# A change to a kernel

A Trainium2 kernel in raw Bass. Each change is traced through the code before it is run; then its result is given, and at the end why.

## The inputs

From the reference program:

~~~python
kernel_name = 'mk_flamingo_gated_d2_seqx_r8_19c38b'
~~~

The reference program's inputs, by name, type and shape:

~~~text
x: float32 [8, 128, 512]
ctx_4096: float32 [8, 128, 512]
mask_1x1xSxS2_ff0: float32 [1, 1, 128, 128]
g_xattn: float32 [2]
g_ffn: float32 [2]
L0_xattn_q_proj_w: float32 [4096, 512]
L0_xattn_k_proj_w: float32 [1024, 512]
L0_xattn_v_proj_w: float32 [1024, 512]
L0_xattn_o_proj_w: float32 [512, 4096]
L0_xattn_q_norm_w: float32 [128]
L0_xattn_k_norm_w: float32 [128]
L0_ffn_up: float32 [16, 32, 128]
L0_ffn_down: float32 [16, 128, 32]
L0_ffn_perm: int32 [512]
L1_xattn_Wt: float32 [128, 128]
L1_xattn_Wp: float32 [128, 128]
L1_xattn_Wg: float32 [128, 128]
L1_xattn_Wz: float32 [128, 16]
L1_xattn_gn_w: float32 [128]
L1_xattn_gn_b: float32 [128]
L1_ffn_gate_w: float32 [8, 512]
L1_ffn_gate_b: float32 [8]
L1_ffn_expert_w: float32 [8, 512, 512]
L1_ffn_expert_b: float32 [8, 512]
~~~

## The kernel

This version passes the check below. Parts that the changes do not touch are left out, as marked.

~~~python
from contextlib import ExitStack
import concourse.bass as bass
from concourse.bass import IndirectOffsetOnAxis
from concourse import mybir
F32 = mybir.dt.float32
F32R = mybir.dt.float32r
I32 = mybir.dt.int32
ALU = mybir.AluOpType
ACT = mybir.ActivationFunctionType
LN_EXP_SET = "natural_log_exp_and_others"
AX_X = mybir.AxisListType.X
P = 128
B = 8
HB = B // 2
D = 512
KT = D // P
T = B * P
HG = 4
G = 8
UNITS = G * B
E = 8
FH = 16
FD = D // FH
HALF = 512
EPS = 1e-5
WARM = 10
# ... lines 27 to 32 stand in the diff
def per_block(col, n):
# ... lines 34 to 36 left out
def newton_rsqrt(eng, sem, count, half, seed, tmp, out, three_halves):
    eng.tensor_tensor(tmp, seed, seed, ALU.mult).then_inc(sem, 1)
    eng.wait_ge(sem, count + 1)
    eng.tensor_tensor(tmp, tmp, half, ALU.mult).then_inc(sem, 1)
    eng.wait_ge(sem, count + 2)
    eng.tensor_tensor(tmp, three_halves[:, 0:tmp.shape[1]], tmp, ALU.subtract).then_inc(sem, 1)
    eng.wait_ge(sem, count + 3)
    return eng.tensor_tensor(out, seed, tmp, ALU.mult)
def layernorm_stats(dve, s, b, step, count):
# ... lines 46 to 68 stand in the diff
    def __init__(self, nc, ctx):
        self.nc, self.ctx, self.sems = nc, ctx, []
    def sb(self, name, shape, dt=F32):
        return self.ctx.enter_context(self.nc.sbuf_tensor(name, shape, dt))
    def sem(self, name):
        self.sems.append(self.nc.alloc_semaphore(name))
        return self.sems[-1]
    def clear_sems(self, sems=None):
        self.nc.clear_and_free_semaphores(self.sems if sems is None else sems)
        self.nc.all_engine_barrier()
def project_kv(nc, d, s):
    with ExitStack() as ctx:
# ... lines 81 to 99 left out
        bn, mv = s.bn, s.mv
# ... lines 101 to 103 left out
        xrstd = m.sb("xrstd1", [P, B])
        first_ld = [m.sem(f"first_ld{kt}") for kt in range(KT)]
# ... lines 106 to 112 stand in the diff
        w_hi_done, w_lo_done = m.sem("kvw_hi_done"), m.sem("kvw_lo_done")
# ... lines 114 to 123 left out
        xval_done, xln_ln, xseed_done = m.sem("xval1_done"), m.sem("xln1_ln"), m.sem("xseed1_done")
# ... lines 125 to 128 left out
        xT_ps = s.ps[5:7]
# ... lines 130 to 135 left out
        def _(sp):
            for kt in range(KT):
                sp.dma_start(ctx_raw[:, kt, 0:HALF], d.ctxT[:, kt, 0:HALF]).then_inc(first_ld[kt], 16)
                sp.dma_start(w_raw[:, 0, kt, :], d.kv_w[0][:, kt, :]).then_inc(first_ld[kt], 16)
            sp.dma_start(ctx_raw[:, :, HALF:T], d.ctxT[:, :, HALF:T]).then_inc(ctx_ld, 16)
            for dst, src in ((s.ident[:, :], d.ident), (qw[:, :], d.qw), (kw[:, :], d.kw),
                             (s.gates[:, 0:2], d.g_xattn), (s.gates[:, 2:4], d.g_ffn)):
# ... lines 143 to 148 stand in the diff
                if n:
                    sp.wait_ge(w_lo_done, KT * (n - 1))
                    src, ld = (d.kv_w[n], w_ld[n % 2]) if n < 5 else (d.wo[0, :, :, :], wo_ld)
                    sp.dma_start(w_raw[:, n % 2, :, :], src).then_inc(ld, 16)
# ... lines 153 to 160 left out
                if i == 3 * B + 2:
                    for q in range(2):
                        sp.wait_ge(kT_stored[q], 16 * (NK // 2))
                        sp.wait_ge(v_stored[q], 16 * (B // 2))
# ... lines 165 to 178 stand in the diff
                act.wait_ge(first_ld[kt], 32)
                act.activation(ctx_hi[:, kt, 0:HALF], ctx_raw[:, kt, 0:HALF], ACT.Copy).then_inc(ctx_hi_done, 1)
            act.wait_ge(ctx_ld, 16)
            for kt in range(KT):
                act.activation(ctx_hi[:, kt, HALF:T], ctx_raw[:, kt, HALF:T], ACT.Copy).then_inc(ctx_hi_done, 1)
# ... lines 184 to 341 left out
def attention(nc, d, s, block):
    with ExitStack() as ctx:
# ... lines 344 to 346 left out
        mv, xln2 = s.mv, s.hid
# ... lines 348 to 377 left out
        x_step, xval_done = m.sem("x1_step"), s.xval2_done
# ... lines 379 to 381 left out
        q_done, q_scaled = m.sem("q_done"), m.sem("q_scaled")
# ... lines 383 to 389 left out
        pv_done, oT_hi_done, oT_lo_done = m.sem("pv_done"), m.sem("oT_hi_done"), m.sem("oT_lo_done")
# ... lines 391 to 397 stand in the diff
        qT_ps, s_ps, pT_ps, oT_ps = s.ps[4], s.ps[5], s.ps[6], s.ps[7]
        def run(eng, stages):
            def step(g, odd, b):
                for stage, ahead in stages:
                    u = 8 * g + b + ahead
                    if not isinstance(u, int) or 0 <= u < UNITS:
                        stage(u, (b + ahead) % B, g + (b + ahead) // B, (odd + (b + ahead) // B) % 2)
            for b in range(2, B):
                step(-1, 1, b)
            for b in range(B):
                step(0, 0, b)
            with eng.Fori(0, (G - 2) // 2) as r:
                for b in range(B):
                    step(2 * r + 1, 1, b)
                for b in range(B):
                    step(2 * r + 2, 0, b)
            for b in range(B):
                step(G - 1, 1, b)
            for b in range(4):
                step(G, 0, b)
        @block.sync
        def _(sp):
# ... lines 420 to 438 left out
                sp.wait_ge(s.v_stored[q], 16 * B)
# ... lines 440 to 445 stand in the diff
            def oT_split(u, b, g, odd):
                act.wait_ge(pv_done, u + 1)
                reached(act, o_done, u)
                act.activation(oT_hi[:, :], oT_ps[:, :], ACT.Copy).then_inc(oT_hi_done, 1)
            def exps(u, b, g, odd):
# ... lines 451 to 456 left out
            def qT_copy(u, b, g, odd):
# ... lines 458 to 460 left out
            def pT_split(u, b, g, odd):
# ... lines 462 to 496 left out
            def seed_ln2(u, b, g, odd):
                if after(u, b, g, HB - 1):
                    act.wait_ge(xval_done, 1)
# ... lines 500 to 502 left out
            def copy_xT(u, b, g, odd):
                if after(u, b, g, HB - 1):
                    for n in (0, 1):
# ... lines 506 to 512 stand in the diff
            def v_split(u, b, g, odd):
# ... lines 514 to 559 left out
        def _(dve):
# ... lines 561 to 589 left out
            def pT_split(u, b, g, odd):
# ... lines 591 to 593 left out
            def accumulate(u, b, g, odd):
                dve.wait_ge(o_done, u + 1)
                reached(dve, acc_done, u)
                dve.scalar_tensor_tensor(out=s.x[:, b, :], in0=o_ps[b % 2][:, :], scalar=s.tgates[:, 0:1],
                                         in1=s.x[:, b, :], op0=ALU.mult, op1=ALU.add).then_inc(acc_done, 1)
            def x_stats(u, b, g, odd):
                if isinstance(g, int) and g == G - 1:
# ... lines 601 to 607 stand in the diff
                        dve.wait_ge(xT_done, n + 1)
                        dve.tensor_copy(s.xT2[:, :, n * P:(n + 1) * P], blocks(xT_ps[n][:, :])).then_inc(xT_copied[0], 1)
            def normalise_ln2(u, b, g, odd):
                if after(u, b, g, HB - 1):
                    dve.wait_ge(xrstd_done, 1)
                    dve.wait_ge(q_done, 8 * G - 8)
                    dve.wait_ge(o_done, 8 * G - 8)
# ... lines 615 to 620 left out
        def _(pe):
            def scores(u, b, g, odd):
# ... lines 623 to 640 left out
            def q_transpose(u, b, g, odd):
# ... lines 642 to 647 left out
            def p_transpose(u, b, g, odd):
# ... lines 649 to 653 left out
                last.then_inc(pT_done, 1)
# ... lines 655 to 660 stand in the diff
                    oh, ol = oT_hi[:, h * P:(h + 1) * P], oT_lo[:, h * P:(h + 1) * P]
# ... lines 662 to 664 left out
                last.then_inc(o_done, 1)
            def values(u, b, g, odd):
# ... lines 667 to 673 left out
# ... lines 674 to 680 stand in the diff
                        pe.wait_ge(xln_done[n // 2], n % 2 + 1)
                        for kt in range(KT):
# ... lines 683 to 691 stand in the diff
        mv, xval, xseed, xtmp, xrstd = s.mv, s.xval, s.xseed, s.xtmp, s.xrstd
        xshift = m.sb("xshift2", [P, B])
        hid, xln2 = s.hid, s.hid
        xT, yU, xg, yT = s.xT2, s.yU, s.xg, s.yT
        mT = s.mT
# ... lines 697 to 701 left out
        row, att, yval = m.sb("att_row", [P, B]), m.sb("att", [P, B]), m.sb("yval", [P, B])
        yln, yseed, ytmp, yrstd = (m.sb(n, [P, B]) for n in ("yln", "yseed", "ytmp", "yrstd"))
# ... lines 704 to 717 stand in the diff
        col_step = m.sem("col_step")
        y_done, x_done, xval3_done = m.sem("y_done"), m.sem("x2_done"), m.sem("xval3_done")
        bn_done, mv_done = m.sem("bn3_done"), m.sem("mv3_done")
        xln3_ln, xseed3_done, xrstd3_done = m.sem("xln3_ln"), m.sem("xseed3_done"), m.sem("xrstd3_done")
        newton3, xshift3_done, xln3_done = m.sem("newton3"), m.sem("xshift3_done"), m.sem("xln3_done")
        p_done, row_done, att_done = m.sem("pp_done"), m.sem("row_done"), m.sem("att_done")
# ... lines 724 to 739 stand in the diff
                        sp.wait_ge(xT_copied[1 - pair], 2)
# ... lines 741 to 766 stand in the diff
            act.activation(xseed[:, H1], xtmp[:, H1], ACT.Exp, scale=-0.5).then_inc(xseed_done, 1)
            def normalise2(b):
                act.activation(xln2[:, b, :], s.x[:, b, :], ACT.Identity, bias=xshift[:, b:b + 1],
                               scale=xrstd[:, b:b + 1]).then_inc(xln_done[2], 1)
            def copy_xT(b):
# ... lines 772 to 819 stand in the diff
            act.wait_ge(yval_done, 1)
            act.activation(yln[:, :], yval[:, :], ACT.Ln, scale=2.0).then_inc(yln_done, 1)
            act.wait_ge(yln_done, 1)
            act.activation(yseed[:, :], yln[:, :], ACT.Exp, scale=-0.5).then_inc(yseed_done, 1)
        @block.gpsimd
        def _(pool):
            def scale_ctx(bs):
# ... lines 827 to 840 stand in the diff
            def add_ctx(bs):
                for b in bs:
                    pool.wait_ge(ctx_scaled, b + 1)
                    pool.wait_ge(xln3_done, b + 1)
                    pool.tensor_tensor(s.x[:, b, :], s.x[:, b, :], ctx_res[:, b, :], ALU.add).then_inc(res_done, 1)
            for c in range(2):
                pool.wait_ge(xT_stored[c], 32)
                for jt in range(KT):
# ... lines 849 to 869 stand in the diff
                dve.wait_ge(z_done, b + 1)
                dve.tensor_copy(s.z[:, b, :], z_ps[b][:, :]).then_inc(z_copied[0], 1)
            def normalise2(b):
                dve.tensor_scalar(xln2[:, b, :], s.x[:, b, :], mv[:, b, 0:1], xrstd[:, b:b + 1],
                                  ALU.subtract, ALU.mult).then_inc(xln_done[1], 1)
            def copy_xT(b):
# ... lines 876 to 882 stand in the diff
            dve.tensor_tensor(s.tw[:, :], s.gn_w[:, :], s.tgates[:, 1:2], ALU.mult).then_inc(col_step, 1)
            dve.tensor_tensor(s.tb[:, :], s.gn_b[:, :], s.tgates[:, 1:2], ALU.mult).then_inc(col_step, 1)
            dve.wait_ge(xseed_done, 2)
            newton_rsqrt(dve, newton, 3, xval[:, H1], xseed[:, H1], xtmp[:, H1], xrstd[:, H1], s.c15)\
                .then_inc(xrstd_done, 1)
            dve.wait_ge(xrstd_done, 2)
# ... lines 889 to 919 stand in the diff
# ... lines 920 to 923 left out
# ... lines 924 to 932 stand in the diff
# ... lines 933 to 940 left out
            dve.tensor_tensor(yval[:, :], att[:, :], att[:, :], ALU.mult).then_inc(att_step, 1)
            dve.wait_ge(att_step, 2)
            dve.wait_ge(gvar_copied, 1)
            dve.tensor_tensor(yval[:, :], yval[:, :], s.gvar[:, :], ALU.mult).then_inc(att_step, 1)
# ... lines 945 to 951 left out
        def _(pe):
            def z_product(b):
                pe.matmul(z_ps[b][:, :], mT[:, :], s.ctx_nat[:, b, :], start=True, stop=True).then_inc(z_done, 1)
            def g_product(b):
                reached(pe, g_copied, b - 1)
                pe.matmul(g_ps[b % 2][:, :], s.wgT[:, :], s.ctx_nat[:, b, :], start=True, stop=True).then_inc(g_done, 1)
            def transpose_y(b):
                pe.wait_ge(yU_ld[0 if b < HB else b // 2 - 1], 16)
                reached(pe, x_done, b - 2)
                for kt in range(KT):
                    last = pe.transpose(y_ps[b % 3][:, kt * P:(kt + 1) * P],
                                        yU[:, kt, b * P:(b + 1) * P], s.ident[:, :])
                last.then_inc(y_done, 1)
            def p_product(b):
                pe.wait_ge(xln3_done, b + 1)
                if b in (2, 3):
                    pe.wait_ge(x_done, b + 5)
# ... lines 969 to 982 stand in the diff
                for kt in range(KT):
                    last = pe.transpose(xT_ps[b % 4][:, kt * P:(kt + 1) * P], xln2[:, b, kt * P:(kt + 1) * P],
                                        s.ident[:, :])
# ... lines 986 to 1037 stand in the diff
                p_product(b)
            pe.wait_ge(row_done, B)
            pe.matmul(att_ps[:, 0:B], s.group_mean[:, :], row[:, :], start=True, stop=True).then_inc(att_done, 1)
def experts(nc, d, s):
    with ExitStack() as ctx:
        m = Mem(nc, ctx)
        xln = s.g
        mv, xval, xseed = s.mv, s.xval, m.sb("xseed4", [P, B])
        xtmp, xrstd, xshift = m.sb("xtmp4", [P, B]), m.sb("xrstd4", [P, B]), m.sb("xshift4", [P, B])
# ... lines 1047 to 1058 left out
        fuller, tiles = m.sb("fuller", [P, E, B]), m.sb("tiles", [P, E])
# ... lines 1060 to 1074 left out
        bn_done, mv_done = m.sem("bn4_done"), m.sem("mv4_done")
        x3_done, xval_done, xshift_done = m.sem("x3_done"), m.sem("xval4_done"), m.sem("xshift4_done")
# ... lines 1077 to 1082 left out
        pos_done, tile_done, scattered = m.sem("pos_done"), m.sem("tile_done"), m.sem("scattered")
# ... lines 1084 to 1090 left out
        gathered, x_done, stored = [m.sem(f"gathered{b}") for b in range(B)], m.sem("x4_done"), m.sem("stored")
        xT_ps, logit_ps, rank_ps, hotT_ps = [s.ps[i] for i in (0, 1, 4, 5)], s.ps[2], s.ps[3], s.ps[4:6]
# ... lines 1093 to 1096 left out
        def run(eng, stages):
            def step(r, j):
                for stage, ahead in stages:
                    t = 2 * r + j + ahead
                    if not isinstance(t, int) or 0 <= t < SORTED:
                        stage(t, (j + ahead) % 2, r + (j + ahead) // 2)
            rounds = SORTED // 2
            for j in range(2):
                step(-1, j)
            for j in range(2):
                step(0, j)
            with eng.Fori(1, rounds - 1) as r:
                for j in range(2):
                    step(r, j)
            for k in range(5):
                step(rounds - 1 + k // 2, k % 2)
# ... lines 1113 to 1191 left out
        def _(pool):
# ... lines 1193 to 1213 left out
            for b in range(B):
                pool.indirect_dma_start(out=y_tok[:, b, :], out_offset=None, in_=d.sorted_y_rows,
                                        in_offset=IndirectOffsetOnAxis(ap=pos_i[:, b:b + 1], axis=0))\
                    .then_inc(gathered[b], 16)
        @block.vector
        def _(dve):
            dve.memset(gate_w[:, :, :], 0.0).then_inc(gate_w_set, 1)
            dve.memset(ones[:, :], 1.0).then_inc(ones_set, 1)
# ... lines 1222 to 1233 stand in the diff
                                  ALU.subtract, ALU.mult).then_inc(xln_done[1], 1)
# ... lines 1235 to 1399 left out
def flamingo(nc, a, out):
    d = Names()
    d.x = a["x"].rearrange("b t n -> t b n")
    d.ctx = a["ctx"].rearrange("b t n -> t b n")
# ... lines 1404 to 1409 left out
    d.perm_col = a["perm_col"]
    d.up, d.down = a["up_l"], a["down_l"]
    d.wt, d.wzT, d.wgT, d.wpT = a["wt"], a["wzT"], a["wgT"], a["wpT"]
    d.group_mean, d.gn_w, d.gn_b = a["group_mean"], a["gn_w"], a["gn_b"]
# ... lines 1414 to 1416 left out
    d.rows_before, d.upto = a["rows_before"], a["upto"].to_broadcast([P, E, E])
# ... lines 1418 to 1424 stand in the diff
    d.sorted_y_rows = d.sorted_y.rearrange("t p n -> (t p) n")
    d.v_scr = nc.dram_tensor("v_scr", (G, P, B, P), F32, kind="Internal").ap()
    with ExitStack() as ctx:
        m = Mem(nc, ctx)
        s = Names()
        s.ps = [ctx.enter_context(nc.psum_tensor(f"bank{i}", [P, D], F32)) for i in range(8)]
        m.sb("arena", [P, ARENA // 4])
        arena = nc.sbuf_base - ARENA
        s.at = lambda name, shape, kb, dt=F32: nc.alloc_sbuf_tensor_at(name, shape, dt, offset=arena + 1024 * kb)
        s.x = s.at("x_sb", [P, B, D], 0)
# ... lines 1435 to 1442 stand in the diff
        s.ident = m.sb("ident_sb", [P, P])
        s.gates, s.tgates = m.sb("gates", [P, 4]), m.sb("tgates", [P, 4])
        s.eps, s.eps_set = m.sb("eps", [P, 1]), m.sem("eps_set")
        s.c15, s.c15_set = m.sb("three_halves", [P, B]), m.sem("three_halves_set")
        s.bn, s.mv, s.xval = m.sb("bn", [P, B, 6]), m.sb("mv", [P, B, 2]), m.sb("xval", [P, B])
        s.xtmp, s.xseed, s.xrstd = m.sb("xtmp", [P, B]), m.sb("xseed", [P, B]), m.sb("xrstd", [P, B])
        s.wt, s.wzT, s.wgT, s.mT = (m.sb(n, [P, P]) for n in ("wt", "wzT", "wgT", "mT"))
        s.wpT, s.group_mean, s.perm_col = m.sb("wpT", [P, P]), m.sb("group_mean", [P, P]), m.sb("perm_col", [P, KT], I32)
        s.up, s.down = m.sb("up", [P, KT, P]), m.sb("down", [P, D])
# ... lines 1452 to 1457 stand in the diff
        s.xT2_copied = [m.sem(f"xT2_copied{i}") for i in range(2)]
# ... lines 1459 to 1468 left out
        Mem(nc, ctx).clear_sems(s.stage_sems)
# ... lines 1470 to 1476 left out
    wzT = np.zeros((P, P), np.float32)
# ... lines 1478 to 1520 left out
~~~

## The check

Each version is built for the chip and then run in the instruction-level simulator with its race detector on. The run must end, and the outputs must be finite and agree with the reference within bounds. A version can fail by a data race, a semaphore race, a deadlock, NaN or inf, wrong values, a read of memory that it has not written, or a refusal by the build. The simulator fills memory that was never written with NaN and refuses most reads of bytes that still belong to an earlier tile. The race detector takes semaphore waits and drains, with what follows from them, as order. Queue order serves between TensorE's matmuls and transposes, except in the row-tile case below; on another engine it does not order a compute instruction's write after an earlier compute instruction's read, whatever the distance. It also counts as data races, when nothing orders them, two engines on one PSUM bank and 32-partition quadrant, reads included; two matmuls from different row tiles of one tiling mode into one bank and quadrant; and two Pool instructions in which different Q7 cores both read or both write the same 16 partitions, the cores being counted from each operand's start partition. A wait on an engine's compute instruction covers its earlier compute instructions. Most reads of SBUF or PSUM bytes last written under another tensor's name are refused, padding included.

## Change 1, to the kernel above

~~~diff
--- before.py
+++ after.py
@@ -27,6 +27,9 @@
 WARM2 = 2
 SORTED = B + E - 1
 ARENA = 144 * 1024
+QTOK = 2 * P
+HALVES = ((0, HB), (HB, B))
+THIRDS = ((0, HB), (HB, HB + 2), (HB + 2, B))
 def reached(eng, sem, value):
     if not (isinstance(value, int) and value <= 0):
         eng.wait_ge(sem, value)
@@ -46,23 +49,22 @@
     dve.bn_stats(s.bn[:, b, :], s.x[:, b, :]).then_inc(step, 1)
     dve.wait_ge(step, count + 1)
     return dve.bn_aggr(s.mv[:, b, :], s.bn[:, b, :])
-def updates_with_stats(dve, s, update, updated, bn_done, mv_done, xval_done, lo=0, hi=B):
-    for i in range(lo, hi + 2):
-        if i < hi:
-            update(i).then_inc(updated, 1)
-        if lo + 1 <= i <= hi:
-            dve.wait_ge(updated, i)
-            dve.bn_stats(s.bn[:, i - 1, :], s.x[:, i - 1, :]).then_inc(bn_done, 1)
-        if i >= lo + 2:
-            dve.wait_ge(bn_done, i - 1)
-            dve.bn_aggr(s.mv[:, i - 2, :], s.bn[:, i - 2, :]).then_inc(mv_done, 1)
-        if i in (HB + 1, B + 1) and i > lo + 1:
-            layernorm_half_var(dve, s, mv_done, i - 1, i // B).then_inc(xval_done, 1)
+def updates_with_stats(dve, s, update, updated, bn_done, mv_done, xval_done, groups):
+    for lo, hi in groups:
+        for i in range(lo, hi + 2):
+            if i < hi:
+                update(i).then_inc(updated, 1)
+            if lo + 1 <= i <= hi:
+                dve.wait_ge(updated, i)
+                dve.bn_stats(s.bn[:, i - 1, :], s.x[:, i - 1, :]).then_inc(bn_done, 1)
+            if i >= lo + 2:
+                dve.wait_ge(bn_done, i - 1)
+                dve.bn_aggr(s.mv[:, i - 2, :], s.bn[:, i - 2, :]).then_inc(mv_done, 1)
+        layernorm_var(dve, s, mv_done, hi, slice(lo, hi)).then_inc(xval_done, 1)
 def negated_shift(dve, s, cols, rstd, shift):
     return dve.scalar_tensor_tensor(out=shift[:, cols], in0=s.mv[:, cols, 0], scalar=-1.0, in1=rstd[:, cols],
                                     op0=ALU.mult, op1=ALU.mult)
-def layernorm_half_var(dve, s, step, count, c=None):
-    cols = slice(0, B) if c is None else slice(c * HB, (c + 1) * HB)
+def layernorm_var(dve, s, step, count, cols):
     dve.wait_ge(step, count)
     return dve.tensor_scalar(s.xval[:, cols], s.mv[:, cols, 1], EPS, 0.5, ALU.add, ALU.mult)
 class Mem:
@@ -106,7 +108,7 @@
         ctx_ld = m.sem("ctx_ld")
         wo_ld = m.sem("wo0_ld")
         w_ld = [m.sem(f"kvw_ld{i}") for i in range(2)]
-        x_ld, mid_ld = m.sem("x_ld"), m.sem("mid_ld")
+        x_ld = m.sem("x_ld")
         small_ld = m.sem("small_ld")
         gates_ready = m.sem("gates_ready")
         ctx_hi_done, ctx_lo_done = m.sem("ctx_hi_done"), m.sem("ctx_lo_done")
@@ -143,6 +145,10 @@
                 sp.dma_start(dst, src).then_inc(small_ld, 16)
             sp.dma_start(w_raw[:, 1, :, :], d.kv_w[1]).then_inc(w_ld[1], 16)
             sp.dma_start(s.x[:, :, :], d.x).then_inc(x_ld, 16)
+            for dst, src in ((s.up[:, :, :], d.up), (s.down[:, :], d.down), (s.perm_col[:, :], d.perm_col),
+                             (s.wt[:, :], d.wt), (s.wzT[:, :], d.wzT), (s.wgT[:, :], d.wgT), (s.wpT[:, :], d.wpT),
+                             (s.group_mean[:, :], d.group_mean), (s.gn_w[:, :], d.gn_w), (s.gn_b[:, :], d.gn_b)):
+                sp.dma_start(dst, src).then_inc(s.mid_ld, 16)
             for i in range(NU):
                 w, b = divmod(i, B)
                 n = {0: 2, B - 2: 3, 2 * B - 2: 4, 3 * B - 2: 5}.get(i)
@@ -165,14 +171,9 @@
                     sp.dma_start(s.v_raw[:, :, :], d.v_scr[0]).then_inc(first_ld[0], 16)
                     sp.dma_start(s.kT[:, :], d.kT_scr[0]).then_inc(first_ld[1], 16)
                     sp.dma_start(s.mask[:, :], d.mask).then_inc(first_ld[2], 16)
-            for dst, src in ((s.up[:, :, :], d.up), (s.down[:, :], d.down), (s.perm_col[:, :], d.perm_col),
-                             (s.wt[:, :], d.wt), (s.wzT[:, :], d.wzT), (s.wgT[:, :], d.wgT), (s.wpT[:, :], d.wpT),
-                             (s.group_mean[:, :], d.group_mean), (s.gn_w[:, :], d.gn_w), (s.gn_b[:, :], d.gn_b)):
-                sp.dma_start(dst, src).then_inc(mid_ld, 16)
             for i in range(3):
                 sp.wait_ge(first_ld[i], 48)
             sp.wait_ge(wo_ld, 16)
-            sp.wait_ge(mid_ld, 160)
         @block.scalar
         def _(act):
             for kt in range(KT):
@@ -391,7 +392,7 @@
         o_done, acc_done = m.sem("o_done"), m.sem("acc_done")
         s.stage_sems = m.sems
         s.q_done, s.o_done, s.acc_done, s.pT_lo_done, s.oT_lo_done = q_done, o_done, acc_done, pT_lo_done, oT_lo_done
-        xT_ps = [s.ps[i] for i in (0, 1, 4, 5)]
+        xT_ps, z_ps = [s.ps[i] for i in (0, 1, 4, 5)], [s.ps[i] for i in (0, 3, 0, 1)]
         def after(u, b, g, last):
             return isinstance(g, int) and g == G - 1 and b == last
         q_ps, o_ps = s.ps[0:2], s.ps[2:4]
@@ -440,6 +441,10 @@
             loads(1)
             with sp.Fori(2, G) as g:
                 loads(g)
+            sp.wait_ge(q_done, 8 * G - 8)
+            sp.wait_ge(o_done, 8 * G - 8)
+            sp.dma_start(s.ctx_nat[:, :, :], d.ctx).then_inc(s.ctx_nat_ld, 16)
+            sp.wait_ge(o_done, UNITS)
         @block.scalar
         def _(act):
             act.wait_ge(qeps_set, 1)
@@ -506,7 +511,21 @@
                         act.wait_ge(xT_done, n + 1)
                         act.activation(s.xT2[:, :, n * P:(n + 1) * P], blocks(xT_ps[n][:, :]), ACT.Copy)\
                             .then_inc(xT_copied[1], 1)
-            run(act, [(oT_split, -2), (exps, 0), (qT_copy, 1), (pT_split, -1), (v_split, 2), (q_stats, 2), (seed_ln2, -3), (copy_xT, -6)]
+            def copy_z(*bs):
+                for n in bs:
+                    act.wait_ge(s.z_done, n + 1)
+                    act.activation(s.z[:, n, :], z_ps[n][:, :], ACT.Copy).then_inc(s.z_copied[1], 1)
+            def copy_z01(u, b, g, odd):
+                if after(u, b, g, B - 2):
+                    copy_z(0, 1)
+            def copy_z2(u, b, g, odd):
+                if after(u, b, g, B - 2):
+                    copy_z(2)
+            def copy_z3(u, b, g, odd):
+                if after(u, b, g, B - 1):
+                    copy_z(3)
+            run(act, [(oT_split, -2), (exps, 0), (copy_z01, 0), (qT_copy, 1), (pT_split, -1), (copy_z2, -1), (copy_z3, -1),
+                      (v_split, 2), (q_stats, 2), (seed_ln2, -3), (copy_xT, -6)]
                 + [(wq_split(kt), 7 - kt) for kt in range(KT)] + [(wo_split(h), 4 - h) for h in range(HG)])
         @block.gpsimd
         def _(pool):
@@ -601,7 +620,7 @@
                     dve.wait_ge(acc_done, u + 1)
                     layernorm_stats(dve, s, b, x_step, 2 * b).then_inc(x_step, 1)
                     if b % HB == HB - 1:
-                        layernorm_half_var(dve, s, x_step, 2 * (b + 1), b // HB).then_inc(xval_done, 1)
+                        layernorm_var(dve, s, x_step, 2 * (b + 1), slice(b + 1 - HB, b + 1)).then_inc(xval_done, 1)
             def copy_xT(u, b, g, odd):
                 if after(u, b, g, HB - 1):
                     for n in (2, 3):
@@ -655,6 +674,8 @@
             def o_proj(u, b, g, odd):
                 pe.wait_ge(oT_lo_done, u + 1)
                 reached(pe, acc_done, u - 1)
+                if after(u, b, g, B - 3):
+                    pe.wait_ge(s.z_copied[1], 2)
                 for h in range(HG):
                     if b == 0:
                         pe.wait_ge(wo_lo_done, 4 * g + h + 1)
@@ -674,7 +695,7 @@
                 pe.matmul(oT_ps[:, :], v_hi[:, b % 4, :], pT_lo[:, :], start=False, stop=True).then_inc(pv_done, 1)
             def transpose_x(u, b, g, odd):
                 if after(u, b, g, HB - 1):
-                    pe.wait_ge(q_scaled, UNITS)
+                    pe.wait_ge(s.z_copied[1], HB)
                     pe.wait_ge(qT_copied, UNITS)
                     pe.wait_ge(masked, UNITS)
                     for n in range(HB):
@@ -683,9 +704,27 @@
                             last = pe.transpose(xT_ps[n][:, kt * P:(kt + 1) * P], xln2[:, n, kt * P:(kt + 1) * P],
                                                 s.ident[:, :])
                         last.then_inc(xT_done, 1)
+            def z_product(n):
+                pe.matmul(z_ps[n][:, :], s.mT[:, :], s.ctx_nat[:, n, :], start=True, stop=True).then_inc(s.z_done, 1)
+            def z01(u, b, g, odd):
+                if after(u, b, g, B - 2):
+                    pe.wait_ge(s.ctx_nat_ld, 16)
+                    pe.wait_ge(q_scaled, u + 1)
+                    pe.wait_ge(acc_done, u - 2)
+                    z_product(0)
+                    z_product(1)
+            def z2(u, b, g, odd):
+                if after(u, b, g, B - 2):
+                    pe.wait_ge(s.z_copied[1], 1)
+                    z_product(2)
+            def z3(u, b, g, odd):
+                if after(u, b, g, B - 1):
+                    pe.wait_ge(q_scaled, UNITS)
+                    z_product(3)
+            pe.wait_ge(s.mid_ld, 16 * 10)
             pe.matmul(oT_ps[:, 0:P], s.wt[:, :], s.wzT[:, :], start=True, stop=True).then_inc(mT_done, 1)
-            run(pe, [(scores, 0), (q_proj, 2), (q_transpose, 1), (p_transpose, -1), (o_proj, -2), (values, -1),
-                     (transpose_x, -5)])
+            run(pe, [(scores, 0), (q_proj, 2), (z01, 0), (q_transpose, 1), (p_transpose, -1), (z3, -1), (o_proj, -2),
+                     (z2, -1), (values, -1), (transpose_x, -5)])
 def middle(nc, d, s, block):
     with ExitStack() as ctx:
         m = Mem(nc, ctx)
@@ -704,14 +743,14 @@
         xval_done, xln_ln, xseed_done = s.xval2_done, s.xln2_ln, s.xseed2_done
         newton, xrstd_done, xshift_done = s.xnewton2, s.xrstd2_done, m.sem("xshift2_done")
         xln_done, xT_done, xT_copied = s.xln2_done, s.xT2_done, s.xT2_copied
-        ctx_nat_ld = m.sem("ctx_nat_ld")
+        ctx_nat_ld = s.ctx_nat_ld
         xT_stored = [m.sem(f"xT2_stored{c}") for c in range(2)]
         gathered = [m.sem(f"xg_gathered{n}") for n in range(2 * KT)]
         up_done, gelu_done, down_done = m.sem("up_done"), m.sem("gelu_done"), m.sem("down_done")
         yT_copied = m.sem("yT_copied")
-        scattered = [m.sem(f"yT_scattered{c}") for c in range(2)]
+        scattered = [m.sem(f"yT_scattered{c}") for c in range(3)]
         yU_ld = [m.sem(f"yU_ld{i}") for i in range(3)]
-        z_done, z_copied = m.sem("z_done"), [m.sem(f"z_copied{i}") for i in range(2)]
+        z_done, z_copied = s.z_done, s.z_copied
         g_done, g_copied = m.sem("g_done"), m.sem("g_copied")
         zbn_done, zmv_done, gmean_done = m.sem("zbn_done"), m.sem("zmv_done"), m.sem("gmean_done")
         dev_step, gvar_done, gvar_copied = m.sem("dev_step"), m.sem("gvar_done"), m.sem("gvar_copied")
@@ -724,16 +763,18 @@
         att_step, yval_done = m.sem("att_step"), m.sem("yval_done")
         yln_done, yseed_done, yrstd_done = m.sem("yln_done"), m.sem("yseed_done"), m.sem("yrstd_done")
         res_done, ctx_scaled, centred = m.sem("res_done"), m.sem("ctx_scaled"), m.sem("centred")
-        xT_ps, z_ps = [s.ps[i] for i in (0, 1, 4, 5)], [s.ps[i] for i in (6, 7, 2, 3, 6, 7, 6, 7)]
-        up_ps, yT_ps, g_ps = s.ps[2:6], s.ps[0:2], s.ps[6:8]
+        xT_ps, z_ps = [s.ps[i] for i in (0, 1, 4, 5)], {4: s.ps[6], 5: s.ps[7], 6: s.ps[2], 7: s.ps[3]}
+        up_ps = [[s.ps[i] for i in pair] for pair in ((6, 7), (2, 3), (4, 5))]
+        yT_ps, g_ps = s.ps[0:2], s.ps[6:8]
         y_ps, p_ps, sm_ps = [s.ps[i] for i in (0, 2, 3)], [s.ps[i] for i in (4, 5, 0, 2)], s.ps[1]
         att_ps = s.ps[6]
-        PACKS = 2 * KT
+        PACKS = 4 * KT
         H1 = slice(HB, B)
+        ZA, ZD = (4, 5), (6, 7)
+        def pack(k):
+            return (k // 2, k % 2) if k < 2 * KT else ((k - 2 * KT) % KT, 2 + (k - 2 * KT) // KT)
         @block.sync
         def _(sp):
-            sp.wait_ge(s.q_done, UNITS)
-            sp.dma_start(s.ctx_nat[:, :, :], d.ctx).then_inc(ctx_nat_ld, 16)
             for c in range(2):
                 for pair in range(2):
                     if c == 0:
@@ -741,26 +782,24 @@
                     else:
                         for i in range(2):
                             sp.wait_ge(xT_copied[i], 3 + pair)
-                    tok = slice(c * HALF + pair * 2 * P, c * HALF + (pair + 1) * 2 * P)
-                    sp.dma_start(d.xT_scr[c][:, pair * 2 * P:(pair + 1) * 2 * P].rearrange("(k p) n -> p k n", p=P),
+                    tok = slice(c * HALF + pair * QTOK, c * HALF + (pair + 1) * QTOK)
+                    sp.dma_start(d.xT_scr[c][:, pair * QTOK:(pair + 1) * QTOK].rearrange("(k p) n -> p k n", p=P),
                                  xT[:, :, tok]).then_inc(xT_stored[c], 16)
-            sp.wait_ge(scattered[0], 16 * KT)
-            sp.dma_start(yU[:, :, 0:HALF], d.yT_scr[0].rearrange("(k p) n -> p k n", p=P)).then_inc(yU_ld[0], 16)
-            sp.wait_ge(s.o_done, UNITS)
-            for e in (0, 1):
-                sp.dma_start(s.exp_w[:, e, :, :], d.exp_w[e]).then_inc(s.exp_ld, 16)
-            sp.wait_ge(scattered[1], 16 * KT)
-            for i in range(2):
-                sp.dma_start(yU[:, :, HALF + i * 2 * P:HALF + (i + 1) * 2 * P],
-                             d.yT_scr[1][:, i * 2 * P:(i + 1) * 2 * P].rearrange("(k p) n -> p k n", p=P))\
-                    .then_inc(yU_ld[1 + i], 16)
-            for e in (2, 3, 6, 7):
+            for c, (lo, hi) in enumerate(THIRDS):
+                sp.wait_ge(scattered[c], 16 * KT)
+                sp.dma_start(yU[:, :, lo * P:hi * P], d.yT_scr[c].rearrange("(k p) n -> p k n", p=P))\
+                    .then_inc(yU_ld[c], 16)
+            for e in (0, 1, 2, 3, 6, 7):
                 sp.dma_start(s.exp_w[:, e, :, :], d.exp_w[e]).then_inc(s.exp_ld, 16)
             sp.wait_ge(y_done, B)
             for e in (4, 5):
                 sp.dma_start(s.exp_w[:, e, :, :], d.exp_w[e]).then_inc(s.exp_ld, 16)
         @block.scalar
         def _(act):
+            def copy_z(b):
+                act.wait_ge(z_done, b + 1)
+                act.activation(s.z[:, b, :], z_ps[b][:, :], ACT.Copy).then_inc(z_copied[1], 1)
+            copy_z(4)
             act.wait_ge(xval_done, 2)
             act.activation(xtmp[:, H1], xval[:, H1], ACT.Ln, scale=2.0).then_inc(xln_ln, 1)
             act.wait_ge(xln_ln, 2)
@@ -772,48 +811,45 @@
                 act.wait_ge(xT_done, b + 1)
                 act.activation(xT[:, :, b * P:(b + 1) * P], blocks(xT_ps[b % 4][:, :]), ACT.Copy)\
                     .then_inc(xT_copied[1], 1)
-            def copy_z(b):
-                act.wait_ge(z_done, b + 1)
-                act.activation(s.z[:, b, :], z_ps[b][:, :], ACT.Copy).then_inc(z_copied[1], 1)
             def copy_g(b):
                 act.wait_ge(g_done, b + 1)
                 act.activation(s.g[:, b, :], g_ps[b % 2][:, :], ACT.Copy).then_inc(g_copied, 1)
             def seed3(c):
-                cols = slice(c * HB, (c + 1) * HB)
+                cols = slice(*THIRDS[c])
                 act.wait_ge(xval3_done, c + 1)
                 act.activation(xtmp[:, cols], xval[:, cols], ACT.Ln, scale=2.0).then_inc(xln3_ln, 1)
                 act.wait_ge(xln3_ln, c + 1)
                 act.activation(xseed[:, cols], xtmp[:, cols], ACT.Exp, scale=-0.5).then_inc(xseed3_done, 1)
             def normalise3(c):
                 act.wait_ge(xshift3_done, c + 1)
-                for b in range(c * HB, (c + 1) * HB):
+                for b in range(*THIRDS[c]):
                     reached(act, p_done, b - HB + 1)
                     act.activation(xln[:, b % HB, :], s.x[:, b, :], ACT.Identity, bias=xshift[:, b:b + 1],
                                    scale=xrstd[:, b:b + 1]).then_inc(xln3_done, 1)
+            copy_z(5)
             act.wait_ge(xshift_done, 1)
             normalise2(5)
             normalise2(7)
             copy_xT(5)
             copy_xT(7)
             act.preload_act_table(ACT.Gelu)
-            for n in range(PACKS):
-                reached(act, down_done, n - 1)
-                for i in range(HG):
-                    act.wait_ge(up_done, HG * n + i + 1)
-                    act.activation(hid[:, HG * (n % 2) + i, :], up_ps[i][:, :], ACT.Gelu).then_inc(gelu_done, 1)
+            for k in range(PACKS):
+                reached(act, down_done, k - 3)
+                for j in range(2):
+                    act.wait_ge(up_done, HG * k + 2 * j + 2)
+                    act.activation(hid[:, 2 * (k % 4) + j, :], up_ps[k % 3][j][:, :], ACT.Gelu).then_inc(gelu_done, 1)
             act.preload_act_table_set(LN_EXP_SET)
-            for b in range(HB, B):
-                copy_z(b)
-            for b in range(3):
+            for b in range(5):
                 copy_g(b)
             seed3(0)
+            copy_g(5)
+            copy_g(6)
             normalise3(0)
-            copy_g(3)
-            copy_g(4)
+            copy_g(7)
             seed3(1)
-            for b in (5, 6, 7):
-                copy_g(b)
             normalise3(1)
+            seed3(2)
+            normalise3(2)
             act.wait_ge(col_step, 3)
             for b in range(B):
                 act.activation(s.z[:, b, :], s.z[:, b, :], ACT.Identity, bias=s.nmean[:, b:b + 1]).then_inc(centred, 1)
@@ -827,14 +863,14 @@
                 for b in bs:
                     pool.tensor_scalar(ctx_res[:, b, :], s.ctx_nat[:, b, :], s.tgates[:, 1:2], s.tb[:, 0:1],
                                        ALU.mult, ALU.add).then_inc(ctx_scaled, 1)
-            def scatter(n):
-                c, jt = divmod(n, KT)
-                pool.wait_ge(yT_copied, n + 1)
+            def scatter(c, jt):
+                lo, hi = THIRDS[c]
+                pool.wait_ge(yT_copied, 2 * jt + 2 if c == 0 else 2 * KT + (c - 1) * KT + jt + 1)
                 pool.indirect_dma_start(out=d.yT_scr[c],
                                         out_offset=IndirectOffsetOnAxis(ap=s.perm_col[:, jt:jt + 1], axis=0),
-                                        in_=yT[:, jt, c * HALF:(c + 1) * HALF], in_offset=None).then_inc(scattered[c], 16)
+                                        in_=yT[:, jt, lo * P:hi * P], in_offset=None).then_inc(scattered[c], 16)
             def rstd3(c):
-                cols = slice(c * HB, (c + 1) * HB)
+                cols = slice(*THIRDS[c])
                 pool.wait_ge(xseed3_done, c + 1)
                 newton_rsqrt(pool, newton3, 3 * c, xval[:, cols], xseed[:, cols], xtmp[:, cols], xrstd[:, cols],
                              s.c15).then_inc(xrstd3_done, 1)
@@ -849,21 +885,25 @@
                     pool.indirect_dma_start(out=xg[:, jt, c * HALF:(c + 1) * HALF], out_offset=None, in_=d.xT_scr[c],
                                             in_offset=IndirectOffsetOnAxis(ap=s.perm_col[:, jt:jt + 1], axis=0))\
                         .then_inc(gathered[c * KT + jt], 16)
-            for n in range(KT):
-                scatter(n)
             pool.wait_ge(ctx_nat_ld, 16)
             pool.wait_ge(col_step, 2)
-            scale_ctx(range(HB))
-            for n in range(KT, PACKS):
-                scatter(n)
-            scale_ctx(range(HB, HB + 2))
+            for jt in range(KT):
+                scatter(0, jt)
+            scale_ctx(range(2))
+            for jt in range(KT):
+                scatter(1, jt)
+            for jt in range(KT):
+                scatter(2, jt)
+            scale_ctx(range(2, HB))
             rstd3(0)
-            scale_ctx(range(HB + 2, B))
-            add_ctx(range(3))
+            scale_ctx(range(HB, B))
+            add_ctx(range(2))
             rstd3(1)
+            add_ctx(range(2, 3))
+            rstd3(2)
             add_ctx(range(3, B))
             pool.wait_ge(yseed_done, 1)
-            newton_rsqrt(pool, newton3, 6, yval[:, :], yseed[:, :], ytmp[:, :], yrstd[:, :], s.c15).then_inc(yrstd_done, 1)
+            newton_rsqrt(pool, newton3, 9, yval[:, :], yseed[:, :], ytmp[:, :], yrstd[:, :], s.c15).then_inc(yrstd_done, 1)
         @block.vector
         def _(dve):
             def copy_z(b):
@@ -876,7 +916,7 @@
                 dve.wait_ge(xT_done, b + 1)
                 dve.tensor_copy(xT[:, :, b * P:(b + 1) * P], blocks(xT_ps[b % 4][:, :])).then_inc(xT_copied[0], 1)
             def z_stats(b):
-                dve.wait_ge(z_copied[b // HB], b % HB + 1)
+                dve.wait_ge(z_copied[0], b - 5) if b in ZD else dve.wait_ge(z_copied[1], b + 1)
                 dve.bn_stats(zbn[:, b, :], s.z[:, b, :]).then_inc(zbn_done, 1)
                 dve.wait_ge(zbn_done, b + 1)
                 dve.bn_aggr(s.zmv[:, b, :], zbn[:, b, :]).then_inc(zmv_done, 1)
@@ -889,31 +929,27 @@
             negated_shift(dve, s, H1, xrstd, xshift).then_inc(xshift_done, 1)
             normalise2(4)
             normalise2(6)
-            copy_z(0)
-            copy_z(1)
             copy_xT(4)
+            copy_z(6)
             copy_xT(6)
-            copy_z(2)
-            copy_z(3)
-            for b in range(HB):
-                z_stats(b)
-            for n in range(PACKS):
-                c, jt = divmod(n, KT)
-                dve.wait_ge(down_done, n + 1)
-                dve.tensor_copy(yT[:, jt, c * HALF:(c + 1) * HALF], yT_ps[n % 2][:, :]).then_inc(yT_copied, 1)
+            copy_z(7)
+            z_stats(0)
+            for k in range(PACKS):
+                jt, q = pack(k)
+                dve.wait_ge(down_done, k + 1)
+                dve.tensor_copy(yT[:, jt, q * QTOK:(q + 1) * QTOK], yT_ps[k % 2][:, 0:QTOK]).then_inc(yT_copied, 1)
+                if k % 2 and k < 2 * (B - 1):
+                    z_stats(k // 2 + 1)
             def update_x(b):
-                if b == HB + 2:
+                if b == HB:
                     shift(0)
                 dve.wait_ge(y_done, b + 1)
                 return dve.scalar_tensor_tensor(out=s.x[:, b, :], in0=y_ps[b % 3][:, :], scalar=s.tgates[:, 2:3],
                                                 in1=s.x[:, b, :], op0=ALU.mult, op1=ALU.add)
             def shift(c):
                 dve.wait_ge(xrstd3_done, c + 1)
-                negated_shift(dve, s, slice(c * HB, (c + 1) * HB), xrstd, xshift).then_inc(xshift3_done, 1)
-            updates_with_stats(dve, s, update_x, x_done, bn_done, mv_done, xval3_done, 0, HB)
-            for b in range(HB, B):
-                z_stats(b)
-            updates_with_stats(dve, s, update_x, x_done, bn_done, mv_done, xval3_done, HB, B)
+                negated_shift(dve, s, slice(*THIRDS[c]), xrstd, xshift).then_inc(xshift3_done, 1)
+            updates_with_stats(dve, s, update_x, x_done, bn_done, mv_done, xval3_done, THIRDS[:1])
             dve.wait_ge(gmean_done, 1)
             dve.tensor_copy(s.gmean[:, :], sm_ps[:, 0:B]).then_inc(dev_step, 1)
             dve.wait_ge(zmv_done, B)
@@ -924,9 +960,12 @@
             dve.tensor_tensor(dev[:, :], dev[:, :], dev[:, :], ALU.mult).then_inc(dev_step, 1)
             dve.wait_ge(dev_step, 3)
             dve.tensor_tensor(dev[:, :], dev[:, :], s.zmv[:, :, 1], ALU.add).then_inc(dev_step, 1)
+            updates_with_stats(dve, s, update_x, x_done, bn_done, mv_done, xval3_done, THIRDS[1:2])
+            updates_with_stats(dve, s, update_x, x_done, bn_done, mv_done, xval3_done, THIRDS[2:3])
+            shift(1)
             for b in range(B):
-                if b == 1:
-                    shift(1)
+                if b == 2:
+                    shift(2)
                 dve.wait_ge(p_done, b + 1)
                 reached(dve, row_done, b - 1)
                 dve.wait_ge(g_copied, b + 1)
@@ -969,14 +1008,13 @@
                 reached(pe, row_done, b - 3)
                 pe.matmul(p_ps[b % 4][:, :], s.wpT[:, :], xln[:, b % HB, :], start=True, stop=True)\
                     .then_inc(p_done, 1)
-            pe.wait_ge(ctx_nat_ld, 16)
             pe.wait_ge(s.pT_lo_done, UNITS)
-            z_product(0)
+            z_product(4)
             pe.wait_ge(s.oT_lo_done, UNITS)
-            z_product(1)
+            z_product(5)
             pe.wait_ge(s.acc_done, UNITS)
-            z_product(2)
-            z_product(3)
+            z_product(6)
+            z_product(7)
             for b in range(HB, B):
                 pe.wait_ge(xln_done[1 + b % 2], (b - HB) // 2 + (1 if b % 2 else 3))
                 pe.wait_ge(xT_copied[0 if b - HB >= 2 else 1], (b - HB) % 2 + 1)
@@ -986,52 +1024,48 @@
                 last.then_inc(xT_done, 1)
             for i in range(2):
                 pe.wait_ge(xT_copied[i], HB)
-            pe.wait_ge(z_copied[0], HB)
-            for n in range(PACKS + 1):
-                if n < PACKS:
-                    c, jt = divmod(n, KT)
-                    pe.wait_ge(gathered[n], 16)
+            pe.wait_ge(z_copied[1], HB + 2)
+            for k in range(PACKS + 2):
+                if k < PACKS:
+                    jt, q = pack(k)
+                    pe.wait_ge(gathered[q // 2 * KT + jt], 16)
+                    reached(pe, gelu_done, 2 * (k - 2))
+                    if k == 1:
+                        pe.wait_ge(z_copied[0], 2)
                     for i in range(HG):
-                        reached(pe, gelu_done, HG * (n - 1) + i + 1)
                         rows = slice(FD * i, FD * (i + 1))
-                        pe.matmul(up_ps[i][:, :], s.up[rows, jt, :], xg[rows, jt, c * HALF:(c + 1) * HALF],
-                                  start=True, stop=True).then_inc(up_done, 1)
-                if n >= 1:
-                    k = n - 1
-                    kt = k % KT
-                    pe.wait_ge(gelu_done, HG * (k + 1))
-                    reached(pe, yT_copied, k - 1)
+                        pe.matmul(up_ps[k % 3][i // 2][:, i % 2 * QTOK:(i % 2 + 1) * QTOK], s.up[rows, jt, :],
+                                  xg[rows, jt, q * QTOK:(q + 1) * QTOK], start=True, stop=True).then_inc(up_done, 1)
+                if k >= 2:
+                    n = k - 2
+                    jt, q = pack(n)
+                    pe.wait_ge(gelu_done, 2 * (n + 1))
+                    reached(pe, yT_copied, n - 1)
                     for i in range(HG):
-                        hh = HG * kt + i
-                        last = pe.matmul(yT_ps[k % 2][FD * i:FD * (i + 1), :], s.down[:, hh * FD:(hh + 1) * FD],
-                                         hid[:, HG * (k % 2) + i, :], start=True, stop=True)
+                        hh = HG * jt + i
+                        last = pe.matmul(yT_ps[n % 2][FD * i:FD * (i + 1), 0:QTOK], s.down[:, hh * FD:(hh + 1) * FD],
+                                         hid[:, 2 * (n % 4) + i // 2, i % 2 * QTOK:(i % 2 + 1) * QTOK],
+                                         start=True, stop=True)
                     last.then_inc(down_done, 1)
-            pe.wait_ge(yT_copied, PACKS - 1)
+            for b in range(2):
+                g_product(b)
+            pe.wait_ge(yT_copied, PACKS)
             for b in range(HB):
                 transpose_y(b)
-            z_product(4)
-            z_product(5)
-            pe.wait_ge(z_copied[1], 1)
-            z_product(6)
-            pe.wait_ge(z_copied[1], 2)
-            z_product(7)
-            pe.wait_ge(z_copied[1], 4)
-            for b in range(3):
-                g_product(b)
-            pe.wait_ge(yT_copied, PACKS)
             pe.wait_ge(zmv_done, B)
             pe.matmul(sm_ps[:, 0:B], s.group_mean[:, :], s.zmv[:, :, 0], start=True, stop=True).then_inc(gmean_done, 1)
-            for b in range(HB, B):
-                transpose_y(b)
+            for b in range(2, 6):
+                g_product(b)
+            transpose_y(4)
+            transpose_y(5)
+            g_product(6)
             p_product(0)
-            g_product(3)
+            transpose_y(6)
+            transpose_y(7)
+            g_product(7)
             p_product(1)
-            g_product(4)
             p_product(2)
-            g_product(5)
             p_product(3)
-            g_product(6)
-            g_product(7)
             pe.wait_ge(dev_step, 4)
             pe.matmul(sm_ps[:, 256:256 + B], s.group_mean[:, :], dev[:, :], start=True, stop=True).then_inc(gvar_done, 1)
             for b in range(HB, B):
@@ -1222,12 +1256,12 @@
             for k in range(B):
                 dve.memset(steps[:, k:k + 1], float(P * k)).then_inc(ones_set, 1)
             def update_x(b):
-                if b == HB + 3:
+                if b == HB + 2:
                     dve.wait_ge(xrstd_done, 1)
                     negated_shift(dve, s, slice(0, HB), xrstd, xshift).then_inc(xshift_done, 1)
                 return dve.scalar_tensor_tensor(out=s.x[:, b, :], in0=s.z[:, b, :], scalar=s.a_col[:, b:b + 1],
                                                 in1=s.x[:, b, :], op0=ALU.mult, op1=ALU.add)
-            updates_with_stats(dve, s, update_x, x3_done, bn_done, mv_done, xval_done)
+            updates_with_stats(dve, s, update_x, x3_done, bn_done, mv_done, xval_done, HALVES)
             dve.wait_ge(xrstd_done, 2)
             for b in range(HB, B):
                 dve.tensor_scalar(xln[:, b, :], s.x[:, b, :], mv[:, b, 0:1], xrstd[:, b:b + 1],
@@ -1418,7 +1452,8 @@
     d.exp_b, d.exp_w = a["exp_b"], a["exp_w_l"]
     d.kT_scr = nc.dram_tensor("kT_scr", (G, P, T), F32, kind="Internal").ap()
     d.xT_scr = [nc.dram_tensor(f"xT_scr{c}", (D, HALF), F32, kind="Internal").ap() for c in range(2)]
-    d.yT_scr = [nc.dram_tensor(f"yT_scr{c}", (D, HALF), F32, kind="Internal").ap() for c in range(2)]
+    d.yT_scr = [nc.dram_tensor(f"yT_scr{c}", (D, (hi - lo) * P), F32, kind="Internal").ap()
+                for c, (lo, hi) in enumerate(THIRDS)]
     d.sorted_x = nc.dram_tensor("sorted_x", (SORTED, P, D), F32, kind="Internal").ap()
     d.sorted_y = nc.dram_tensor("sorted_y", (SORTED, P, D), F32, kind="Internal").ap()
     d.sorted_x_rows = d.sorted_x.rearrange("t p n -> (t p) n")
@@ -1435,8 +1470,8 @@
         s.xT_hi, s.xT_lo = s.at("xT_hi", [P, KT, T], 16, F32R), s.at("xT_lo", [P, KT, T], 32, F32R)
         s.w_hi, s.w_lo = s.at("w_hi", [P, 2, KT, D], 48, F32R), s.at("w_lo", [P, 2, KT, D], 64, F32R)
         s.w_raw = s.at("w_raw", [P, 2, KT, D], 128)
-        s.ctx_nat, s.z = s.at("ctx_nat", [P, B, D], 16), s.at("z", [P, B, D], 32)
-        s.hid, s.g = s.at("hid", [P, 2 * HG, HALF], 48), s.at("g_sb", [P, B, D], 64)
+        s.ctx_nat, s.z = s.at("ctx_nat", [P, B, D], 64), s.at("z", [P, B, D], 32)
+        s.hid, s.g = s.at("hid", [P, 2 * HG, HALF], 48), s.at("g_sb", [P, B, D], 16)
         s.xT2 = s.yU = s.at("xT2", [P, KT, T], 112)
         s.xg = s.yT = s.at("xg", [P, KT, T], 128)
         s.exp_w, s.exp_ld = s.at("exp_w", [P, E, KT, D], 80), m.sem("exp_ld")
@@ -1452,6 +1487,8 @@
         s.gn_w, s.gn_b, s.tw, s.tb = (m.sb(n, [P, 1]) for n in ("gn_w", "gn_b", "tw", "tb"))
         s.zmv, s.gmean, s.gvar = m.sb("zmv", [P, B, 2]), m.sb("gmean", [P, B]), m.sb("gvar", [P, B])
         s.nmean, s.a_col = m.sb("nmean", [P, B]), m.sb("a_col", [P, B])
+        s.ctx_nat_ld = m.sem("ctx_nat_ld")
+        s.mid_ld, s.z_done, s.z_copied = m.sem("mid_ld"), m.sem("z_done"), [m.sem(f"z_copied{i}") for i in range(2)]
         s.mT_copied, s.xval2_done, s.xln2_ln = m.sem("mT_copied"), m.sem("xval2_done"), m.sem("xln2_ln")
         s.xseed2_done, s.xnewton2, s.xrstd2_done = m.sem("xseed2_done"), m.sem("xnewton2"), m.sem("xrstd2_done")
         s.xln2_done, s.xT2_done = [m.sem(f"xln2_done{i}") for i in range(3)], m.sem("xT2_done")
~~~

### Trace

1. Hunks in order.
- Constants: `QTOK` = 256, `HALVES`, `THIRDS` = (0,4),(4,6),(6,8).
- `updates_with_stats` loops over groups; `layernorm_var` takes a slice.
- `project_kv`: the ten small loads move earlier, onto the kernel-wide `s.mid_ld`; `sp.wait_ge(mid_ld, 160)` is removed.
- `attention`: `z_ps` = banks 0,3,0,1; SP loads `s.ctx_nat`; ACT gains `copy_z01/2/3`; PE gains `z01/z2/z3`, waits on `s.z_copied[1]` and `s.mid_ld`.
- `middle` setup: `z_ps` for b = 4..7 in banks 6,7,2,3; `up_ps` = pairs (6,7),(2,3),(4,5); `PACKS` = 16; three `scattered`.
- `middle` SP, ACT, Pool, DVE: `yU` loads by thirds, two Gelus per pack, scatters by thirds, `newton3` count 9, reordered `z_stats` and updates.
- `middle` PE: `z_product(4..7)`, new up and down matmuls 256 columns wide, reordered `g_product`, `transpose_y`, `p_product`.
- `experts`: `HALVES`, shift at b = 6.
- `flamingo`: three `yT_scr`; `ctx_nat` moves to 64 KiB, `g_sb` to 16 KiB; new semaphores.

2. The up matmuls. The new line is `pe.matmul(up_ps[k % 3][i // 2][:, i % 2 * QTOK:(i % 2 + 1) * QTOK], s.up[rows, jt, :], xg[rows, jt, ...])` with `rows = slice(FD * i, FD * (i + 1))` and `FD = D // FH` = 32. Both operands therefore start at partition 0, 32, 64, 96 for i = 0..3, with K = 32. The Trainium skill, "TensorE: Matmul & The Clock Gate", states that the row of the tile position comes from the start partition of `lhsT`/`rhs`, so the four i are four different row tiles. `s.up[rows, jt, :]` has 128 columns, so each output covers all 128 partitions, all four quadrants.

3. Pack k = 0 by hand. i = 0: row tile 0, bank 6, columns 0:256. i = 1: row tile 32, bank 6, columns 256:512. i = 2: row tile 64, bank 7, columns 0:256. i = 3: row tile 96, bank 7, columns 256:512. k = 1 uses banks 2,2,3,3; k = 7 (7 % 3 = 1) again 2,2,3,3; k = 15 uses 6,6,7,7. The old code wrote `up_ps[i]` with `up_ps = s.ps[2:6]`, one bank per row tile.

4. Does anything order i = 0 before i = 1? The `for i in range(HG)` loop lost its only wait, `reached(pe, gelu_done, HG * (n - 1) + i + 1)`, and now holds only `rows` and the matmul. The waits on `gathered`, `gelu_done` and `z_copied[0]` all stand before the loop. No PE wait on `up_done` and no drain sits between the two matmuls. The Trainium skill, "PSUM — Partial Sum Buffer", states that different row tiles cannot access one bank at the same time, that software must synchronise them, and that two such writes into one bank and quadrant raise a collision; disjoint columns do not help, because the guard is by bank and quadrant. The check names this exact case and excludes queue order across row tiles. So i = 0 and i = 1 of pack 0 race on bank 6, on every schedule that reaches this loop.

5. Build legality. Each output is 256 fp32, inside one bank. The down matmuls write `yT_ps[n % 2][32i:32i+32, 0:256]` from `hid[:, ..., 256 columns]`, K = 128, column tiles in separate quadrants. `yT_scr[c]` has (hi − lo)·128 = 512, 256, 256 columns, matching `yT[:, jt, lo*P:hi*P]` and `yU[:, :, lo*P:hi*P]`. The arena only swaps two 16 KiB offsets. The semaphore total cannot be formed from the printed lines; growth is one or two.

6. Can attention deadlock before that loop? With G − 1 = 7, u = 56 + b. PE step(7,6): `z01` (u = 62) waits `q_scaled` ≥ 63 and `acc_done` ≥ 60; `o_proj` for u = 59 ran in step(7,5), so DVE can reach 60. `q_proj` for u = 62 ran in step(7,4). In the same step `o_proj` handles u = 60, b = 4, no new wait. PE step(7,7): `z3` sees b = 6, inactive; `o_proj` u = 61, b = 5 = B − 3, waits `z_copied[1]` ≥ 2, given by ACT `copy_z01` in step(7,6), which needs only `z_done` ≥ 2 and earlier stages. Then `z2` (b = 6) makes `z_done` 3. PE step(8,0): `z3` makes 4. ACT `copy_z2` in step(7,7), `copy_z3` in step(8,0); `transpose_x` (b + ahead = −5, b = 3) also falls in step(8,0), after `z3`, and its wait for 4 is met. No cycle among these lines.

7. Banks in attention. z0 goes to bank 0 (`q_ps[0]`): `q_scaled` ≥ 63 covers u = 62 if that semaphore marks the reader. z1 goes to bank 3 (`o_ps[1]`): `acc_done` ≥ 60 covers u = 59, and u = 61 waits for the copy. z2 reuses bank 0 after `z_copied[1]` ≥ 1. z3 goes to bank 1 after `q_scaled` ≥ 64. The bodies of `q_proj`, `q_stats` and the readers of `q_ps` are left out.

8. `ctx_nat` at 64 KiB overlays `w_lo` (64–80 KiB). SP loads it after `q_done` ≥ 56 and `o_done` ≥ 56, the same pair `normalise_ln2` uses before writing `hid` over `w_hi`; which `w_lo` slot group 7 reads is in lines left out. `s.z` at 32 KiB overlays `xT_lo`; `copy_z(0)` writes `z[:,0,:]`, bytes 0–2 KiB, which is kt = 0, tokens 0..511 of `xT_lo`, while `q_proj` for u = 63 was issued before `z01`, and `z_done` covers it. The wait of `z01` on `s.mT`'s copy is not printed. These places stay undecided from the printed lines.

9. `mid_ld`: ten DMAs give 160, and PE waits `16 * 10` before the `wt`/`wzT` matmul. Pool's `perm_col` reads follow `xT_stored`, downstream of PE work after that wait. DVE reads `gn_w` in `middle` after attention waits on `o_done`, also downstream. Ordered.

10. Counts in `middle`. `z_done` continues 5..8 for b = 4..7, matching `b + 1`. `z_copied[1]` reaches 6 after `copy_z(5)` = `HB + 2`; `z_copied[0]` reaches 2, and `b - 5` gives 1, 2. Gelu j of pack k waits `up_done` ≥ 4k + 2j + 2, both writers of its bank. Pack k waits `gelu_done` ≥ 2(k − 2), which frees pack k − 3's banks. `hid` slot k % 4 waits `down_done` ≥ k − 3. `scatter(0, jt)` waits 2jt + 2; c = 1 waits 9 + jt; c = 2 waits 13 + jt, matching `pack`. `yT` aliases `xg`, and the copy of block (jt, q) follows `down_done`, after that block's up matmuls. `z_stats` runs for 1..7 at k = 1..13. `newton3` uses 0, 3, 6, then 9. These agree.

11. Weighing. No printed line points to a refusal or a deadlock. The overlays in steps 7 and 8 are possible faults only, and would most likely be races as well. The fault of step 4 is certain: two matmuls from row tiles 0 and 32 write bank 6, all quadrants, with no wait between them. The forecast is a data race, a PSUM bank conflict in the first up pack.

Verdict before the run: it fails with a data race (chance of passing: 3 in 100).

### Result

The version failed with a data race.

~~~text
PsumBankConflict: PSUM bank conflict (core 0): PE WRITE(bank6) and the earlier PE WRITE(bank6) both use PSUM bank 6, partitions 0-31, and nothing orders them: the earlier instruction is PE instruction #3018 and engine PE is only synchronized with PE instructions through #3017. PSUM collision: two Tensor Engine matmuls from different row tiles (stationary operands at SBUF partitions 0 and 32, tiling mode 32x128) write the same PSUM bank quadrant (partitions 0-127 and 0-127) without ordering. The PE array runs different row tiles of one tiling mode concurrently; on trn2 this is NRT error 1004 (PSUM_COLLISION) at 4 or more fp32 columns per matmul and silently wrong sums at 1-2 columns.
Prior Instruction I-6562 :  PE Matmult wait:S[xg_gathered0]>=16 out=[dt.float32@bank6_set:[[512, 128], [1, 256]]] in=[dt.float32@xg_60_set:[[4096, 32], [1, 256]], dt.float32@up_set:[[512, 32], [1, 128]]] start_tensor_calc=True stop_tensor_calc=True tile_size=(32, 128) tile_position=(0, 0)  update:S[up_done]++1
Current Instruction I-6563 :  PE Matmult out=[dt.float32@bank6_set+256:[[512, 128], [1, 256]]] in=[dt.float32@xg_60_set+131072:[[4096, 32], [1, 256]], dt.float32@up_set+16384:[[512, 32], [1, 128]]] start_tensor_calc=True stop_tensor_calc=True tile_size=(32, 128) tile_position=(32, 0)  update:S[up_done]++1
~~~

## Trying a fix

Step 4 found it: I-6562 (rows at partition 0) and I-6563 (partition 32) are i = 0 and i = 1 of pack 0, both in bank 6 with no wait between. A repair can make each bank's second matmul wait on its first, without losing the 512-column Gelu or the three bank pairs. Issuing 0, 2, 1, 3 with one `up_done` wait supplies that; Gelu counts must follow the new order.

~~~diff
--- before.py
+++ after.py
@@ -837,5 +837,5 @@
                 reached(act, down_done, k - 3)
                 for j in range(2):
-                    act.wait_ge(up_done, HG * k + 2 * j + 2)
+                    act.wait_ge(up_done, HG * k + j + 3)
                     act.activation(hid[:, 2 * (k % 4) + j, :], up_ps[k % 3][j][:, :], ACT.Gelu).then_inc(gelu_done, 1)
             act.preload_act_table_set(LN_EXP_SET)
@@ -1033,5 +1033,7 @@
                     if k == 1:
                         pe.wait_ge(z_copied[0], 2)
-                    for i in range(HG):
+                    for i in (0, 2, 1, 3):
+                        if i == 1:
+                            pe.wait_ge(up_done, HG * k + 2)
                         rows = slice(FD * i, FD * (i + 1))
                         pe.matmul(up_ps[k % 3][i // 2][:, i % 2 * QTOK:(i % 2 + 1) * QTOK], s.up[rows, jt, :],
~~~

Matmuls 0 and 2 write different banks; the wait for 4k + 2 then orders them before 1 and 3. Gelu 0 waits for 4k + 3, which covers 0 and 1, and Gelu 1 for 4k + 4. Reuse of a pair stays behind `gelu_done`. PE waits only on its own earlier work, so no cycle arises. The remaining risk is a second fault in the reordered `g_product`, `transpose_y` and `p_product`, or in the unprinted place of `ctx_res`; their printed counts agree. Chance of passing: 85 in 100.

The patched version passed the check.

The run confirms that the fault is cured and that nothing else in the check objects; no chip ran it. The patch keeps the bank pairs; a separate bank for each of the four row tiles, as before the change, would also serve but gives those pairs up. The wait gives up the overlap of all four row tiles of one pack: of its matmuls at most the pair 0, 2 or the pair 1, 3 runs together, and matmul 1 also waits for 2 in the other bank. The two hunks were tested only together.

## Why change 1 failed

The rule that decides the case is given by the check and by the Trainium skill's page "PSUM — Partial Sum Buffer": different row tiles of one tiling mode may not write one bank and quadrant without ordering, and disjoint columns are no excuse. Before the change the same four row tiles each had a bank of their own, `up_ps[i]` of `s.ps[2:6]`; that protected the loop, with no wait inside the first pack.

The fault would also show on a chip: the page reports error 1004 from 4 fp32 columns per matmul, and these have 256 (not run).

The trace in hindsight. Steps 2 to 4 decided it. Steps 7 and 8 left places undecided that rested on left-out lines. The patched version keeps those places and passed, so the build, the attention waits and those overlays raised nothing in the simulator.

To carry over. When matmuls whose operands start at different 32-partition offsets are repacked into fewer PSUM banks, list bank and quadrant per matmul: two matmuls from different row tiles of one tiling mode need an order, such as a wait or a drain, if they write one bank and quadrant, even at disjoint columns; another bank or another quadrant also serves.
